# A change to a kernel

A Trainium2 kernel in raw Bass. Each change is traced through the code before it is run; then its result is given, and at the end why.

## The inputs

From the reference program:

~~~python
kernel_name = 'mk_xattn_ffn_d2_seqx_r8_a9e6c0'
~~~

The reference program's inputs, by name, type and shape:

~~~text
x: float32 [32, 128, 128]
ctx_1024: float32 [32, 120, 128]
mask_BxS2_bk0: bool [32, 120]
mask_1x1xSxS2_ik0: int32 [1, 1, 128, 120]
L0_xattn_ln_x_w: float32 [128]
L0_xattn_ln_x_b: float32 [128]
L0_xattn_ln_l_w: float32 [128]
L0_xattn_ln_l_b: float32 [128]
L0_xattn_Wq: float32 [128, 512]
L0_xattn_Wkv: float32 [128, 1024]
L0_xattn_q_scale: float32 [64]
L0_xattn_k_scale: float32 [64]
L0_xattn_Wo: float32 [512, 128]
L0_xattn_ln_o_w: float32 [128]
L0_xattn_ln_o_b: float32 [128]
L0_ffn_Wm: float32 [1536, 128]
L0_ffn_Wp: float32 [128, 1536]
L0_ffn_Wc1: float32 [32, 128]
L0_ffn_Wc2: float32 [1536, 32]
L1_xattn_w_q: float32 [128, 128]
L1_xattn_w_k: float32 [128, 128]
L1_xattn_w_v: float32 [128, 128]
L1_xattn_w_o: float32 [128, 128]
L1_ffn_g1: float32 [128]
L1_ffn_Wq: float32 [128, 128]
L1_ffn_Wdkv: float32 [128, 64]
L1_ffn_Wuk: float32 [64, 128]
L1_ffn_Wuv: float32 [64, 128]
L1_ffn_Wo: float32 [128, 128]
L1_ffn_g2: float32 [128]
L1_ffn_gate_w: float32 [128, 8]
L1_ffn_w1: float32 [8, 128, 256]
L1_ffn_w2: float32 [8, 256, 128]
~~~

## The kernel

This version passes the check below. Parts that the changes do not touch are left out, as marked.

~~~python
from contextlib import ExitStack, contextmanager
import concourse.bass as bass
from concourse import mybir
ALU = mybir.AluOpType
ACT = mybir.ActivationFunctionType
AX = mybir.AxisListType
F32 = mybir.dt.float32
BF16 = mybir.dt.bfloat16
I32 = mybir.dt.int32
U32 = mybir.dt.uint32
U8 = mybir.dt.uint8
P = 128
# ... lines 13 to 25 left out
def wait(eng, sem, value):
    if isinstance(value, int) and value <= 0:
        return
    eng.wait_ge(sem, value)
# ... lines 30 to 32 left out
    def sem(name):
        given.append(nc.alloc_semaphore(f"{phase}_{name}"))
        return given[-1]
# ... lines 36 to 38 left out
def mega_kernel(nc, x_in, ctx_in, ctxT_in, keep_in, qk_mask_in, cols_in, lnow_in, lnob_in, wq0_in, wkv0_in, wo0_in,
# ... lines 40 to 42 left out
    with ctx:
        def sb(name, shape, dt=F32, stack=ctx):
            return stack.enter_context(nc.sbuf_tensor(name, shape, dt))
# ... lines 46 to 75 left out
        router = dict(same_entry=sb("same_entry", [P, P]), earlier=sb("earlier", [P, P]), history=sb("history", [P, Q4]),
                      maskT=sb("maskT", [P, 3, P]), done=sb("done", [P, 1], I32), wc1=ffn_weights["wc1"], wc2=ffn_weights["wc2"],
                      pooledT=pooledT)
        search = search_tiles(sb)
# ... lines 80 to 84 left out
        l0_ffn(nc, "ffn", psum, X, X2, X3, *moments_of, ident, ones, ffn_weights, router, shared, True)
        attention16(nc, "l1", True, psum, X2, X2, *moments_of, ident, ident_bf, cols, l1_weights, mla_weights, shared, ctxT_in, None,
                    router, search)
# ... lines 88 to 91 left out
        moe(nc, "moe", psum, X2, X3, stats6, mean, rms, mhalf, small, ident, ones, cols, moe_weights, out, router, search)
        flag = nc.values_load(router["done"][0:1, 0:1], min_val=0, max_val=1)
        with nc.If(flag == 0):
            nc.all_engine_barrier()
            l0_ffn(nc, "ffn_again", psum, X, X2, X3, *moments_of, ident, ones, ffn_weights, router, shared, False)
# ... lines 97 to 112 left out
def there(n):
    return not isinstance(n, int) or 0 <= n < B
def l0_attention(nc, psum, X, stats6, mean, rstd, mhalf, small, ident, ident_bf, ones, cols,
# ... lines 116 to 120 left out
    with ExitStack() as sems, ExitStack() as st:
        def sb(name, shape, dt=F32):
            return st.enter_context(nc.sbuf_tensor(name, shape, dt))
        sem = sems.enter_context(signals(nc, "l0"))
# ... lines 125 to 158 left out
        with nc.Block() as block:
            @block.sync
            def _(sp):
# ... lines 162 to 170 left out
                sp.dma_start(lnow[:, :], lnow_in.broadcast_to([P, D])).then_inc(weights_loaded, 16)
                sp.dma_start(lnob[:, :], lnob_in.broadcast_to([P, D])).then_inc(weights_loaded, 16)
# ... lines 173 to 200 left out
            def _(dve):
# ... lines 202 to 219 left out
                for r in (0, 64):
                    dve.tensor_scalar(keep_row[r:r + 1, :, 0:C], keep8[r:r + 1, :].rearrange("a (b c) -> a b c", b=B), 1.0, -NEG_MAX,
                                      ALU.subtract, ALU.mult)
# ... lines 223 to 242 left out
        names = ("ln_made ln_turned kvT_made squared qT_scaled q_proj q_copied kc_proj kc_copied kl_proj kl_copied vc_proj vc_copied "
                 "vl_proj vl_copied ss_summed ss_ready norm_inverted normed qT_turned qT_copied kcT_turned kcT_copied "
                 "klT_turned klT_copied y_stats y_aggr y_var_ready y_inverted y_normed y_weighted y_biased x_added "
                 "x_stats all_scales keep_copied projected projection_taken").split()
# ... lines 247 to 251 left out
        sum_repeated, r_turned, r_copied, pv_done, out_scaled = (
            by_unit(n) for n in ("sum_repeated", "r_turned", "r_copied", "pv_done", "out_scaled"))
# ... lines 254 to 270 left out
        with nc.Block() as block:
            @block.tensor
            def _(pe):
# ... lines 274 to 292 left out
                def turn_kc(m):
                    if there(m):
                        wait(pe, s["normed"], m + 1)
                        wait(pe, s["kc_copied"], min(m + 2, B) if isinstance(m, int) else m + 2)
# ... lines 297 to 299 left out
                def turn_q(m):
                    if there(m):
                        wait(pe, s["normed"], m + 1)
                        wait(pe, s["kl_copied"], min(m + 2, B) if isinstance(m, int) else m + 2)
# ... lines 304 to 323 left out
                def scores(n, u, par):
                    if there(n):
# ... lines 326 to 331 left out
                        for r in range(2):
                            pe.matmul(psum[:, 2 * u + r, 0:2 * K], first_row[64 * r:64 * r + 64, :],
                                      keep_now[par][64 * r:64 * r + 64, :].unsqueeze(1).broadcast_to([64, 2, K]),
# ... lines 335 to 348 left out
                def turn_probs1(n, u):
                    if there(n):
# ... lines 351 to 353 left out
                        else:
                            wait(pe, out_scaled[0], n + 1)
# ... lines 356 to 381 left out
                def project(n):
                    if there(n):
                        wait(pe, out_scaled[1], n + 1)
                        for c in range(4):
                            mm = pe.matmul(psum[:, 5, 0:D], outT[:, c, :], wo[:, c, :], start=(c == 0), stop=(c == 3))
                        mm.then_inc(s["projected"], 1)
# ... lines 388 to 410 left out
            def _(act):
# ... lines 412 to 421 left out
                def make_kvT(m):
                    if there(m):
# ... lines 424 to 426 left out
                        act.activation(kvT[:, 0:C], psum[:, 6, 0:C], ACT.Identity, bias=LNX_B, scale=LNX_W)
                        act.activation(kvT[:, C:K], psum[:, 6, P:2 * P], ACT.Identity, bias=LNL_B,
# ... lines 429 to 451 left out
                def exponentials(n, u):
                    if there(n):
# ... lines 454 to 457 left out
                        for h in range(4):
                            e = act.activation(probs[u][:, h, :], psum[:, 2 * u + h // 2, (h % 2) * K:(h % 2 + 1) * K], ACT.Exp,
                                               bias=n_max[u][:, h:h + 1], accum_out=sums[u][:, h:h + 1])
# ... lines 461 to 466 left out
                def copy_sums(n, u):
                    if there(n):
                        wait(act, r_turned[u], n + 1)
                        wait(act, out_scaled[1 - u], n if u == 0 else n + 1)
                        act.copy(r_spread[:, :, :], psum[:, 4, 0:2 * P].rearrange("p (b q) -> p b q", b=2)).then_inc(r_copied[u], 1)
                def take_projection(n):
                    if there(n):
                        wait(act, s["projected"], n + 1)
# ... lines 475 to 495 left out
            def _(dve):
                def norm_inputs(m):
                    if there(m):
                        if isinstance(m, int) and m >= FIRST:
                            wait(dve, s["all_scales"], 2 * ((m - FIRST) // CHUNK + 1))
                        wait(dve, s["ln_turned"], m)
                        dve.tensor_scalar(ln_x[:, :], row(X, m), mean[:, entries(m)], rstd[:, entries(m)], ALU.subtract, ALU.mult)
                        dve.tensor_scalar(ln_c[0:C, :], row(CT[0:C], m), mean_c[0:C, entries(m)], rstd_c[0:C, entries(m)],
                                          ALU.subtract, ALU.mult).then_inc(s["ln_made"], 1)
# ... lines 505 to 530 left out
                def invert_sums(n, u):
                    if there(n):
# ... lines 533 to 537 left out
                        dve.tensor_copy(r_wide[u][:, :, :].rearrange("p (j r) w -> p j r w", r=2),
                                        r_sums[u][:, :].rearrange("p (r j) -> p j r", r=2).unsqueeze(3).broadcast_to([P, 2, 2, HD])
# ... lines 540 to 545 left out
                def scale_out(n, u):
                    if there(n):
                        wait(dve, pv_done[u], n + 1)
                        wait(dve, r_copied[u], n + 1)
                        if u == 0:
                            wait(dve, s["projected"], n)
                        dve.tensor_tensor(outT[:, 2 * u:2 * u + 2, :], psum[:, 5, 0:256].rearrange("p (b q) -> p b q", b=2),
                                          r_spread[:, :, :], ALU.mult).then_inc(out_scaled[u], 1)
# ... lines 554 to 562 left out
                def y_normalize(n):
                    if there(n):
                        wait(dve, s["y_inverted"], n + 1)
                        wait(dve, s["y_weighted"], n)
                        dve.tensor_scalar(y_norm[:, :], y[:, :], y_moment[:, 0:1], y_rstd[:, :], ALU.subtract,
# ... lines 568 to 590 left out
            def _(pool):
# ... lines 592 to 596 left out
                def norm_qk(m):
                    if there(m):
# ... lines 599 to 601 left out
                        pool.tensor_tensor(qkn[:, :, :].rearrange("p a (h d) -> p (a h) d", d=HD),
                                           qk[:, :, :].rearrange("p a (h d) -> p (a h) d", d=HD),
                                           r_norm[:, :].unsqueeze(2).broadcast_to([P, 3 * H, HD]), ALU.mult).then_inc(s["normed"], 1)
# ... lines 605 to 624 left out
                def later_scales(n):
                    if isinstance(n, int) and -2 < n <= 2:
# ... lines 627 to 643 left out
def l0_ffn(nc, phase, psum, X, X2, XN, stats6, mean, rstd, mhalf, small, ident, ones, weights, router, shared, first_only):
    with ExitStack() as sems, ExitStack() as st:
        def sb(name, shape, dt=F32):
            return st.enter_context(nc.sbuf_tensor(f"{phase}_{name}", shape, dt))
        wm, wp, wc1, wc2 = (weights[k] for k in ("wm", "wp", "wc1", "wc2"))
        same_entry, earlier, history, maskT, done, pooledT = (
            router[k] for k in ("same_entry", "earlier", "history", "maskT", "done", "pooledT"))
# ... lines 651 to 678 left out
        ffn_step(nc, phase, psum, bufs, X, X, X2, XN, stats6, mean, (rstd, small, mhalf), wm, wp, None, pooledT, ident, None, 1,
                 constants, router, shared)
# ... lines 681 to 686 left out
def make_constants(pool, router, shared, zeroed, selected):
    same_entry, earlier = router["same_entry"], router["earlier"]
    own_rows, pairs, own_slots, ONE, bias = (shared[k] for k in ("own_rows", "row_pairs", "own_slots", "ONE", "mla_bias"))
# ... lines 690 to 692 left out
    pool.memset(bias[:, 0, :], 0.0).then_inc(zeroed, 1)
# ... lines 694 to 700 left out
    pool.affine_select(out=bias[:, 0, :], in_=bias[:, 0, :], compare_op=ALU.is_ge, fill=-1e9, base=0,
# ... lines 702 to 729 left out
    for bias in (shared["l1_bias"], shared["mla_bias"]):
        for b in range(1, 4):
            for c in range(4):
                r = (c + b) % 4
                pool.wait_ge(selected, n)
                pool.tensor_copy(bias[32 * r:32 * r + 32, b, :], bias[32 * c:32 * c + 32, 0, :]).then_inc(selected, 1)
                n += 1
def moments(dve, stats6, mean, small, step):
    m_even, v_even, m_odd, v_odd = (stats6[:, :, i] for i in (1, 2, 4, 5))
    dve.tensor_tensor(small[:, 0, :], m_even, m_odd, ALU.add)
    dve.tensor_tensor(small[:, 1, :], m_even, m_odd, ALU.subtract)
# ... lines 741 to 747 left out
def entries(n, count=1):
    return slice(n, n + count) if isinstance(n, int) else bass.ds(n, count)
# ... lines 750 to 757 left out
def ffn_step(nc, phase, psum, bufs, SRC, X, X2, XN, stats6, mean, scales, wm, wp, maskT, pooledT, ident, done, step,
             constants=None, router=None, shared=None):
# ... lines 760 to 762 left out
    with ExitStack() as sems, ExitStack() as st:
        sem = sems.enter_context(signals(nc, f"{phase}_step{step}"))
# ... lines 765 to 851 left out
        if scales:
            @block.gpsimd
            def _(pool):
                inverse_roots(pool, rstd, scales[1][:, 0, :], scales[2], slice(GB, B)).then_inc(all_scales, 1)
                if constants:
                    constants(pool, router, shared, zeroed, selected)
        @block.vector
        def _(dve):
            def load_in(g):
                wait(dve, in_turned, g)
                for b in range(GB):
# ... lines 863 to 866 left out
                    else:
                        i = dve.tensor_scalar(zn[:, b, :], src, mean[:, entries(n)], rstd[:, entries(n)], ALU.subtract, ALU.mult)
                i.then_inc(in_ready, 1)
            def activate(g, f):
# ... lines 871 to 875 left out
                else:
                    active = maskT[:, f % 3, entries(g * GB + (f // 3) * B, GB)].unsqueeze(2).broadcast_to([P, GB, P])
# ... lines 878 to 920 left out
def route(nc, phase, psum, pooledT, wc1, wc2, same_entry, earlier, history, maskT, done, ident, ones, flag, step):
    with ExitStack() as sems, ExitStack() as st:
        def sb(name, shape, dt=F32):
            return st.enter_context(nc.sbuf_tensor(f"{phase}_{name}_{step}", shape, dt))
        sem = sems.enter_context(signals(nc, f"{phase}_route{step}"))
# ... lines 926 to 962 left out
        def _(pe):
            with where_not_done(pe, flag):
# ... lines 965 to 971 left out
                def total_trials(round_):
                    pe.wait_ge(counted, round_ + 2)
                    pe.matmul(psum[:, 2, 0:3], same_entry[:, :], count[:, :], start=True, stop=True).then_inc(totalled, 1)
                with pe.Fori(0, DIGITS // UNROLL) as i:
                    for k in range(UNROLL):
                        total_trials(i * UNROLL + k)
                total_trials(DIGITS)
# ... lines 979 to 991 left out
        def _(dve):
# ... lines 993 to 997 left out
            with where_not_done(dve, flag):
# ... lines 999 to 1012 left out
                def count_trials(base, trials, round_):
                    dve.tensor_tensor(trial[:, 0:trials], found[:, :].broadcast_to([P, trials]), bits[:, 0:trials],
# ... lines 1015 to 1035 left out
                then(dve.memset(bits[:, 0:1], 1))
                count_trials(at[0], 1, DIGITS)
                at[0] += 3
                then(dve.memset(digit[:, :], 0.0))
                then(dve.tensor_tensor(threshold[:, :], found[:, :].bitcast(F32), sign[:, :], ALU.mult))
                then(dve.tensor_scalar(equal[:, :], logits[:, :], threshold[:, :], None, ALU.is_equal, ALU.add, accum_out=count[:, 1:2]))
                dve.tensor_scalar(hit[:, :], logits[:, :], threshold[:, :], None, ALU.is_gt, ALU.add,
                                  accum_out=count[:, 0:1]).then_inc(counted, 1)
                dve.wait_ge(totalled, DIGITS + 3)
                dve.tensor_scalar(need[:, :], total, -1.0, float(F_ITER), ALU.mult, ALU.add)
                then(dve.tensor_copy(offset[:, :], psum[:, 3, 0:1]))
                then(dve.memset(u[:, :], 1.0))
                then(dve.tensor_tensor_scan(rank[:, :], u[:, :], equal[:, :], offset[:, :], ALU.mult, ALU.add))
                then(dve.scalar_tensor_tensor(equal[:, :], rank[:, :], need[:, :], equal[:, :], ALU.is_le, ALU.mult))
                then(dve.tensor_tensor(chosen[:, :], hit[:, :], equal[:, :], ALU.add))
                then(dve.tensor_tensor(combined[:, :], history[:, :], chosen[:, :], ALU.max))
                then(dve.tensor_tensor(hit[:, :], combined[:, :], history[:, :], ALU.subtract))
                then(dve.tensor_copy(history[:, :], combined[:, :]))
                dve.tensor_scalar(combined[:, :], hit[:, :], 1.0, None, ALU.mult, ALU.add, accum_out=count[:, 0:1]).then_inc(mask_ready, 1)
                dve.wait_ge(mask_turned, 1)
                dve.tensor_copy(maskT[:, :, :], psum[:, 5, 0:3 * P].rearrange("p (j c) -> p j c", j=3))
                then(dve.tensor_scalar(novelty[:, :], psum[:, 6, 0:1], 1.0 / (B * F_ITER), None, ALU.mult))
                then(dve.tensor_scalar(little[:, :], novelty[:, :], 0.7, None, ALU.is_lt))
                then(dve.tensor_copy(done[:, :], little[:, :]))
ROUNDS = 8
UNIT = 4.0 ** (1 - ROUNDS)
def search_tiles(sb):
# ... lines 1063 to 1069 stand in the diff
                final_count=sb("final_count", [P, 2]), offset=sb("offset", [P, 1]), need=sb("need", [P, 1]),
                novelty=sb("novelty", [P, 1]), little=sb("little", [P, 1], I32))
def first_trials(dve, t):
    for d in range(3):
        dve.memset(t["bias"][:, d:d + 1], 0.5 * UNIT - (d + 1))
    dve.memset(t["per_unit"][:, :], UNIT)
    return dve.memset(t["below4"][:, :], 2.0 * UNIT)
def run_round_steps(eng, body):
    for n in range(-2, 4):
        body(n, n % 2, n // 2)
    with eng.Fori(0, ROUNDS - 2) as i:
        body(2 * i + 4, 0, i + 2)
        body(2 * i + 5, 1, i + 2)
    for n in range(2 * ROUNDS, 2 * ROUNDS + 2):
        body(n, n % 2, n // 2)
    with eng.Fori(0, B // 2 - 3 - ROUNDS) as i:
        body(2 * i + 2 * ROUNDS + 2, 0, i + ROUNDS + 1)
        body(2 * i + 2 * ROUNDS + 3, 1, i + ROUNDS + 1)
    for n in range(B - 4, B + 2):
        body(n, n % 2, n // 2)
def attention16(nc, kind, l1, psum, XI, XO, stats6, mean, rstd, mhalf, small, ident, ident_bf, cols,
                weights, joined_from, shared, ctxT_in, moe_weights, router, search):
    H, HD = 16, 8
    K = C if l1 else P
    G1 = cols[:, 6:7]
    steps = run_round_steps if router else lambda eng, body: run_steps(eng, lambda n, par: body(n, par, None))
    with ExitStack() as sems, ExitStack() as st:
        def sb(name, shape, dt=F32):
            return st.enter_context(nc.sbuf_tensor(f"{kind}_{name}", shape, dt))
        sem = sems.enter_context(signals(nc, kind))
        wq, wk, wv, wo = (weights[k] for k in ("wq", "wk", "wv", "wo"))
        V, ONE, own_slots, joined = (shared[k] for k in ("V", "ONE", "own_slots", "joined"))
        bias = shared["l1_bias" if l1 else "mla_bias"]
# ... lines 1103 to 1108 left out
        with nc.Block() as block:
            if joined_from:
                @block.tensor
                def _(pe):
                    pe.matmul(psum[0:32, 0, 0:B], router["wc1"][:, :], router["pooledT"][:, :], start=True, stop=True).then_inc(z_done, 1)
                    pe.transpose(psum[0:LAT, 6, 0:D], joined_from["wdkv"][:, :], ident[:, :]).then_inc(w_turned, 1)
                    pe.wait_ge(z_taken, 1)
                    for q in range(4):
                        mm = pe.matmul(psum[32 * q:32 * q + 32, 1, 0:Q4], search["zr"][:, :], router["wc2"][:, q * Q4:(q + 1) * Q4],
                                       start=True, stop=True)
                    mm.then_inc(logits_done, 1)
                    pe.wait_ge(w_copied, 1)
                    pe.matmul(psum[:, 7, 0:D], shared["wdkvT"][:, :], joined_from["wk"][:, :], start=True, stop=True)
                    pe.matmul(psum[:, 7, D:2 * D], shared["wdkvT"][:, :], joined_from["wv"][:, :], start=True, stop=True).then_inc(w_joined, 1)
                    pe.wait_ge(counted_first, 1)
                    pe.matmul(psum[:, 2, 0:1], router["same_entry"][:, :], search["count"][:, 0:1], start=True, stop=True).then_inc(totalled_first, 1)
                @block.scalar
                def _(act):
                    act.wait_ge(z_done, 1)
                    act.activation(search["zr"][:, :], psum[0:32, 0, 0:B], ACT.Relu).then_inc(z_taken, 1)
                    act.wait_ge(w_turned, 1)
                    act.copy(shared["wdkvT"][:, :], psum[0:LAT, 6, 0:D]).then_inc(w_copied, 1)
                    act.wait_ge(w_joined, 1)
                    act.copy(joined[:, :, :], psum[:, 7, 0:2 * D].rearrange("p (w d) -> p w d", w=2))
            @block.vector
            def _(dve):
                moments(dve, stats6, mean, small, step)
                dve.tensor_scalar(small[:, 0, :], small[:, 3, :], LN_EPS, None, ALU.add).then_inc(var_ready, 1)
                if not l1:
                    dve.tensor_scalar(small[:, 1, :], small[:, 3, :], 1.0 + RMS_EPS, RMS_EPS * LN_EPS, ALU.mult,
                                      ALU.add).then_inc(var_ready, 1)
                if router:
                    t = search
# ... lines 1142 to 1147 stand in the diff
                    dve.tensor_scalar(t["hit"][:, :], t["logits"][:, :], 0.0, None, ALU.is_ge, ALU.add,
                                      accum_out=t["count"][:, 0:1]).then_inc(counted_first, 1)
                    dve.wait_ge(totalled_first, 1)
                    dve.tensor_scalar(t["positive"][:, :], psum[:, 2, 0:1], float(F_ITER), None, ALU.is_ge).then_inc(search_step, 1)
                    dve.wait_ge(search_step, 2)
                    dve.tensor_scalar(t["sign"][:, :], t["positive"][:, :], 2.0, -1.0, ALU.mult, ALU.add).then_inc(search_step, 1)
                    dve.tensor_scalar(t["wanted"][:, :], t["positive"][:, :], float(4 * F_ITER - 2 * F_FULL - 2),
                                      float(F_FULL - 2 * F_ITER + 2), ALU.mult, ALU.add)
                    dve.wait_ge(search_step, 3)
                    dve.tensor_scalar(t["u"][:, :], t["logits"][:, :], t["sign"][:, :], 0.0, ALU.mult, ALU.max).then_inc(search_step, 1)
                    dve.wait_ge(search_step, 4)
                    dve.tensor_scalar(t["bits"][:, :], t["u"][:, :].bitcast(I32), 15, 0xFFFF, ALU.logical_shift_right,
                                      ALU.bitwise_and).then_inc(search_step, 1)
                    dve.wait_ge(search_step, 5)
                    dve.tensor_copy(t["key"][:, :], t["bits"][:, :]).then_inc(search_step, 1)
                    dve.wait_ge(search_step, 6)
                    dve.tensor_scalar(t["bits"][:, :], t["u"][:, :].bitcast(I32), 0x7FFF, None, ALU.bitwise_and).then_inc(search_step, 1)
                    dve.wait_ge(search_step, 7)
                    dve.tensor_scalar(t["low"][:, :], t["bits"][:, :], 1.0, None, ALU.add)
            @block.gpsimd
            def _(pool):
                pool.wait_ge(var_ready, 1 if l1 else 2)
                inverse_roots(pool, rstd, small[:, 0, :], mhalf, slice(0, FIRST))
                if not l1:
                    inverse_roots(pool, scale, small[:, 1, :], mhalf, slice(0, FIRST))
        centred = sb("centred", [P, D])
        zn = sb("zn16", [P, D])
# ... lines 1175 to 1186 left out
        z_turned = sem("z_turned")
        z_copied = sem("z_copied")
        x_out_made = sem("x_out_made")
        scales_made = sem("scales_made")
        qkv_proj = sem("qkv_proj")
        q_copied = sem("q_copied")
        k_copied = sem("k_copied")
        v_copied = sem("v_copied")
        q_spread = sem("q_spread")
        scored = sem("scored")
        max_a_taken = sem("max_a_taken")
        max_b_taken = sem("max_b_taken")
        b_shifted = sem("b_shifted")
        a_exp_done = sem("a_exp_done")
        b_exp_done = sem("b_exp_done")
        turned = [sem(f"turned{g}") for g in range(4)]
        copied = [sem(f"copied{g}") for g in range(4)]
        multiplied = [sem(f"multiplied{g}") for g in range(4)]
        sums_inverted = sem("sums_inverted")
        out_scaled = sem("out_scaled")
        projected = sem("projected")
        projection_added = sem("projection_added")
        x_stats = sem("x_stats")
        c_loaded = [sem(f"c_loaded{i}") for i in range(2)]
        moe_weights_loaded = sem("moe_weights_loaded")
        tried = sem("tried")
        totalled = sem("totalled")
# ... lines 1214 to 1219 stand in the diff
            return router and (not isinstance(k, int) or 0 <= k < 2 * ROUNDS)
        def copy_input(eng, m):
            if there(m):
                wait(eng, z_turned, m + 1)
                wait(eng, qkv_proj, m)
                if l1:
                    eng.tensor_copy(zT[:, :], psum[:, 7, 0:P]).then_inc(z_copied, 1)
                else:
                    eng.tensor_scalar(zT[:, :], psum[:, 7, 0:P], G1, None, ALU.mult).then_inc(z_copied, 1)
        def copy_group(copy, eng, n, g):
            if there(n):
                wait(eng, turned[g], n + 1)
                wait(eng, multiplied[g], n)
                copy(probsT[0:K, g, :, :], psum[0:K, 4 + g % 2, :].rearrange("k (j q) -> k j q", j=4)).then_inc(copied[g], 1)
        def copy_values(copy, eng, m, par):
            if there(m):
                wait(eng, k_copied, m + 1)
                wait(eng, multiplied[3], m - 1)
                placed = V[par][0:K, :].rearrange("k (s c) -> k s c", s=4)[:, :, 0:P].rearrange("k s (t w) -> k s t w", w=32)
                copy(placed[:, :, :, 0:HD],
                     psum[0:K, 7, 3 * P:4 * P].rearrange("k (s t d) -> k s t d", s=4, d=HD)).then_inc(v_copied, 1)
        with nc.Block() as block:
            @block.tensor
            def _(pe):
                def turn_input(m):
                    if there(m):
# ... lines 1246 to 1260 left out
                def scores(n, par):
                    if there(n):
# ... lines 1263 to 1267 left out
                        for b in range(4):
                            for c in range(4):
                                rows = slice(32 * ((c + b) % 4), 32 * ((c + b) % 4) + 32)
                                pe.matmul(psum[32 * c:32 * c + 32, b, 0:4 * K], ident_bf[rows, rows],
                                          bias[rows, b, :].unsqueeze(1).broadcast_to([32, 4, K]),
                                          start=True, stop=False, skip_group_check=True)
                        for s in range(4):
                            for t in range(4):
                                mm = pe.matmul(psum[:, t, s * K:(s + 1) * K], QX[par][32 * t:32 * t + 32, s, :],
                                               kT[par][32 * t:32 * t + 32, :], start=False, stop=(s == 3),
                                               skip_group_check=True)
                        mm.then_inc(scored, 1)
                def turn_group(n, par, g):
                    if there(n):
                        wait(pe, a_exp_done if g < 2 else b_exp_done, n + 1)
                        wait(pe, copied[(g + 2) % 4], n if g < 2 else n + 1)
                        for j in range(4):
                            tr = pe.transpose(psum[0:K, 4 + g % 2, j * P:(j + 1) * P], probs[par][:, 4 * g + j, :], ident[:, :])
                        tr.then_inc(turned[g], 1)
                def multiply_v(n, par, g):
                    if there(n):
                        wait(pe, copied[g], n + 1)
                        if g == 0:
                            wait(pe, v_copied, n + 1)
                            wait(pe, projection_added, n)
                        for tile in range(4):
                            pe.matmul(psum[32 * tile:32 * tile + 32, 6, 0:P], V[par][0:K, g * P + 32 * tile:g * P + 32 * tile + 32],
                                      probsT[0:K, g, tile, :], start=(g == 0), stop=(g == 3), skip_group_check=True)
                        for tile in range(4):
                            mm = pe.matmul(psum[32 * tile:32 * tile + 32, 6, P:2 * P], ONE[0:K, 32 * g:32 * g + 32],
                                           probsT[0:K, g, tile, :], start=False, stop=(g == 3), skip_group_check=True)
                        mm.then_inc(multiplied[g], 1)
                def project(n):
# ... lines 1301 to 1323 stand in the diff
                    turn_group(n, par, 0)
                steps(pe, body)
            @block.scalar
            def _(act):
                def copy_q(m):
                    if there(m):
                        wait(act, qkv_proj, m + 1)
                        wait(act, q_spread, m)
                        act.mul(qT[:, :], psum[:, 7, P:2 * P], float(HD) ** -0.5).then_inc(q_copied, 1)
                def copy_k(m, par):
                    if there(m):
                        wait(act, qkv_proj, m + 1)
                        wait(act, scored, m - 1)
                        act.copy(kT[par][:, :], psum[:, 7, 2 * P:2 * P + K]).then_inc(k_copied, 1)
                def exp_a(n, par):
                    if there(n):
                        wait(act, max_a_taken, n + 1)
                        wait(act, turned[1], n - 1)
                        for h in range(8):
                            e = act.activation(probs[par][:, h, :], psum[:, h // 4, (h % 4) * K:(h % 4 + 1) * K], ACT.Exp,
                                               bias=n_max[par][:, h:h + 1])
                        e.then_inc(a_exp_done, 1)
                def exp_b(n, par):
                    if there(n):
                        wait(act, b_shifted, n + 1)
                        act.activation(probs[par][:, 8:16, :], probs[par][:, 8:16, :], ACT.Exp).then_inc(b_exp_done, 1)
                def try_number(k, d):
# ... lines 1351 to 1356 stand in the diff
                            c.then_inc(tried, 1)
                def body(n, par, k):
                    copy_q(n + 1)
                    copy_group(act.copy, act, n - 1, 2)
                    copy_k(n + 1, 1 - par)
                    exp_b(n, par)
                    if router and par == 1:
                        try_number(k, 1)
                    copy_group(act.copy, act, n, 0)
                    if router and par == 1:
                        try_number(k, 2)
                    exp_a(n + 1, 1 - par)
                    if router and par == 0:
                        try_number(k, 0)
                steps(act, body)
            @block.vector
            def _(dve):
                def max_a(n, par):
                    if there(n):
                        wait(dve, scored, n + 1)
                        dve.tensor_reduce(n_max[par][:, 0:8].rearrange("p (c j) -> p c j", c=2),
                                          psum[:, 0:2, 0:4 * K].rearrange("p c (j k) -> p c j k", k=K), AX.X, ALU.max,
                                          negate=True).then_inc(max_a_taken, 1)
                def max_b(n, par):
                    if there(n):
                        wait(dve, scored, n + 1)
# ... lines 1383 to 1385 left out
                def shift_b(n, par):
                    if there(n):
                        wait(dve, max_b_taken, n + 1)
                        wait(dve, turned[3], n - 1)
                        wait(dve, turned[2], n - 1)
                        dve.tensor_tensor(probs[par][:, 8:16, :].rearrange("p (c j) k -> p c j k", c=2),
                                          psum[:, 2:4, 0:4 * K].rearrange("p c (j k) -> p c j k", k=K),
                                          n_max[par][:, 8:16].rearrange("p (c j) -> p c j", c=2).unsqueeze(3).broadcast_to([P, 2, 4, K]),
                                          ALU.add).then_inc(b_shifted, 1)
                def invert_sums(n):
                    if there(n):
                        wait(dve, multiplied[3], n + 1)
                        wait(dve, out_scaled, n)
                        dve.reciprocal(r_sums[:, :], psum[:, 6, P:2 * P]).then_inc(sums_inverted, 1)
                def scale_out(n):
                    if there(n):
                        wait(dve, sums_inverted, n + 1)
                        wait(dve, projected, n)
                        dve.tensor_tensor(outT[:, :], psum[:, 6, 0:P], r_sums[:, :], ALU.mult).then_inc(out_scaled, 1)
                def add_projection(n):
                    if there(n):
                        wait(dve, projected, n + 1)
                        if not l1:
                            wait(dve, x_out_made, n + 1)
                        dve.tensor_tensor(row(XO, n), psum[:, 6, 2 * P:3 * P], row(XO, n), ALU.add).then_inc(projection_added, 1)
                def take_stats(n):
# ... lines 1412 to 1463 stand in the diff
            def _(pool):
                def centre(m):
                    if there(m):
                        wait(pool, z_made, m)
                        if not l1:
                            wait(pool, x_out_made, m)
                        pool.tensor_tensor(centred[:, :], row(XI, m), mean[:, entries(m)].broadcast_to([P, D]),
                                           ALU.subtract).then_inc(x_centred, 1)
                def norm_input(m):
                    if there(m):
                        wait(pool, x_centred, m + 1)
                        wait(pool, z_turned, m)
                        pool.tensor_tensor(zn[:, :], centred[:, :], (rstd if l1 else scale)[:, entries(m)].broadcast_to([P, D]),
                                           ALU.mult).then_inc(z_made, 1)
                def norm_output(m):
                    if there(m) and not l1:
                        wait(pool, x_centred, m + 1)
                        pool.tensor_tensor(row(XO, m), centred[:, :], rstd[:, entries(m)].broadcast_to([P, D]),
                                           ALU.mult).then_inc(x_out_made, 1)
                def spread_q(m, par):
                    if there(m):
                        wait(pool, q_copied, m + 1)
# ... lines 1486 to 1491 stand in the diff
                        inverse_roots(pool, rstd, small[:, 0, :], mhalf, some).then_inc(scales_made, 1)
                        if not l1:
                            inverse_roots(pool, scale, small[:, 1, :], mhalf, some).then_inc(scales_made, 1)
                    if isinstance(n, int) and n == 2:
                        pool.wait_ge(scales_made, 4 if l1 else 8)
                def body(n, par, k):
                    centre(n + 1)
# ... lines 1499 to 1504 stand in the diff
                @block.sync
                def _(sp):
                    for tile, src in moe_weights:
                        sp.dma_start(tile[...], src).then_inc(moe_weights_loaded, 16)
                    sp.wait_ge(moe_weights_loaded, 16 * len(moe_weights))
            if l1:
                @block.sync
                def _(sp):
                    def load(m, par):
                        wait(sp, qkv_proj, m - 1)
                        sp.dma_start(cT[par][:, :], ctxT_in[entries(m)].rearrange("a d t -> (a d) t")).then_inc(c_loaded[par], 16)
                    load(0, 0)
                    load(1, 1)
                    with sp.Fori(0, B // 2 - 1) as i:
                        load(2 * i + 2, 0)
                        load(2 * i + 3, 1)
def moe(nc, phase, psum, X2, X3, stats6, mean, rms, mhalf, small, ident, ones, cols, weights, out, router, search):
    NE, HID, HALVES = 8, 256, 2
    G2 = cols[:, 7:8]
    N = GB * P
    with ExitStack() as sems, ExitStack() as st:
        def sb(name, shape, dt=F32):
            return st.enter_context(nc.sbuf_tensor(f"{phase}_{name}", shape, dt))
        sem = sems.enter_context(signals(nc, phase))
        w1, w2, gate = (weights[k] for k in ("w1", "w2", "gate"))
        index = sb("index", [P, NE])
# ... lines 1531 to 1579 left out
        with nc.Block() as block:
            @block.tensor
            def _(pe):
# ... lines 1583 to 1611 left out
                def total_ends():
                    pe.wait_ge(ends_counted, 1)
                    pe.matmul(psum[:, 7, 0:1], router["same_entry"][:, :], search["final_count"][:, 0:1], start=True, stop=True)
                    pe.matmul(psum[:, 7, 1:2], router["earlier"][:, :], search["final_count"][:, 1:2], start=True,
                              stop=True).then_inc(ends_totalled, 1)
                def total_gain():
                    pe.wait_ge(gain_counted, 1)
                    pe.matmul(psum[:, 7, 2:3], ones[:, :], search["count"][:, 0:1], start=True, stop=True).then_inc(gain_totalled, 1)
                def body(g, par, final=False):
                    for i in range(NC_):
# ... lines 1622 to 1624 left out
                        if router and isinstance(g, int) and g == 0 and i == 9:
                            total_ends()
                        if router and final and i == 1:
# ... lines 1628 to 1670 left out
            def _(dve):
# ... lines 1672 to 1678 left out
                def choose(g):
# ... lines 1680 to 1688 left out
                    dve.tensor_tensor(margin[:, :], best[:, :, 0], best[:, :, 1], ALU.subtract).then_inc(s["margin_done"], 1)
# ... lines 1690 to 1710 left out
                def find_threshold():
                    t = search
                    i = t["ints"]
                    dve.tensor_copy(i[:, 0:1], t["high"][:, :])
                    then(dve.tensor_scalar(t["low_found"][:, :], t["below4"][:, :], -0.0625, -0.5, ALU.mult, ALU.add))
# ... lines 1716 to 1719 left out
                def count_ends():
                    t = search
# ... lines 1722 to 1726 left out
                def rank_equals():
                    t = search
# ... lines 1729 to 1732 left out
                def choose_channels():
                    t = search
                    then(dve.scalar_tensor_tensor(t["rank"][:, :], t["rank"][:, :], t["need"][:, :], t["equal"][:, :], ALU.is_le, ALU.mult))
                    then(dve.tensor_tensor(t["chosen"][:, :], t["hit"][:, :], t["rank"][:, :], ALU.add))
                def count_gain():
                    t = search
                    then(dve.tensor_tensor(t["rank"][:, :], router["history"][:, :], t["chosen"][:, :], ALU.max))
                    then(dve.tensor_tensor(t["hit"][:, :], t["rank"][:, :], router["history"][:, :], ALU.subtract))
                    dve.tensor_scalar(t["rank"][:, :], t["hit"][:, :], 1.0, None, ALU.mult, ALU.add,
                                      accum_out=t["count"][:, 0:1]).then_inc(gain_counted, 1)
                def end_or_not():
                    t = search
# ... lines 1745 to 1747 left out
                    then(dve.tensor_copy(router["done"][:, :], t["little"][:, :]))
                def body(g, par, final=False):
                    for e in range(NE):
# ... lines 1751 to 1754 left out
                        dve.tensor_tensor(prod[e % 2][:, :, :], psum[:, 5 + e % 2, :].rearrange("p (b d) -> p b d", b=GB),
                                          combine[par][:, :, e:e + 1].broadcast_to([P, GB, D]), ALU.mult).then_inc(weighted[e], 1)
# ... lines 1757 to 1762 left out
                        if router and isinstance(g, int) and g == 0:
# ... lines 1764 to 1773 left out
                        if router and final and e == 2:
# ... lines 1775 to 1850 left out
~~~

## The check

Each version is built for the chip and then run in the instruction-level simulator with its race detector on. The run must end, and the outputs must be finite and agree with the reference within bounds. A version can fail by a data race, a semaphore race, a deadlock, NaN or inf, wrong values, a read of memory that it has not written, or a refusal by the build. The simulator fills memory that was never written with NaN and refuses most reads of bytes that still belong to an earlier tile.

## Change 1, to the kernel above

~~~diff
--- before.py
+++ after.py
@@ -1063,7 +1063,7 @@
     return dict(zr=sb("zr", [32, B]), logits=sb("logits", [P, Q4]), u=sb("u", [P, Q4]), bits=sb("bits", [P, Q4], I32),
                 key=sb("key", [P, Q4]), low=sb("low", [P, Q4]), low_here=sb("low_here", [P, Q4]), above=sb("above", [P, Q4]),
                 tried=sb("tried", [P, 3, Q4], BF16), count=sb("count", [P, 3]), totals=sb("totals", [P, 12]), digit4=sb("digit4", [P, 1]),
-                offsets=sb("offsets", [P, 3]), bias=sb("trial_bias", [P, 3]), below4=sb("below4", [P, 1]), per_unit=sb("per_unit", [P, 1]),
+                offsets=sb("offsets", [P, 3]), bias=sb("trial_bias", [P, 3]), below=sb("below", [P, 1]), below4=sb("below4", [P, 1]), four=sb("four", [P, 1]), per_unit=sb("per_unit", [P, 1]),
                 positive=sb("positive", [P, 1]), sign=sb("sign", [P, 1]), wanted=sb("wanted", [P, 1]), high=sb("high", [P, 1]),
                 ints=sb("ints", [P, 4], I32), low_found=sb("low_found", [P, 1]), threshold=sb("threshold", [P, 1]),
                 hit=sb("hit", [P, Q4]), equal=sb("equal", [P, Q4]), rank=sb("rank", [P, Q4]), chosen=sb("chosen", [P, Q4]),
@@ -1142,6 +1142,7 @@
                     for d in range(3):
                         dve.memset(t["offsets"][:, d:d + 1], -(d + 1.0))
                     first_trials(dve, t)
+                    dve.memset(t["four"][:, :], 4.0)
                     dve.wait_ge(logits_done, 1)
                     dve.tensor_copy(t["logits"][:, :], psum[:, 1, 0:Q4]).then_inc(search_step, 1)
                     dve.wait_ge(search_step, 1)
@@ -1214,6 +1215,9 @@
         digit_read = sem("digit_read")
         trials_ready = sem("trials_ready")
         halved = sem("halved")
+        below_made = sem("below_made")
+        bias_made = sem("bias_made")
+        below4_made = sem("below4_made")
         def row(T, n):
             return T[:, entries(n), :].rearrange("p a d -> p (a d)")
         def round_there(k):
@@ -1301,23 +1305,22 @@
                     if there(n):
                         wait(pe, out_scaled, n + 1)
                         pe.matmul(psum[:, 6, 2 * P:3 * P], outT[:, :], wo[:, :], start=True, stop=True).then_inc(projected, 1)
-                def total_trials(k, n):
+                def total_trials(k):
                     if round_there(k):
                         wait(pe, tried, k + 1)
-                        wait(pe, out_scaled, n + 1)
                         pe.matmul(psum[:, 6, 3 * P:3 * P + 12], router["same_entry"][:, :],
                                   search["count"][:, :].unsqueeze(2).broadcast_to([P, 3, 4]), start=True, stop=True).then_inc(totalled, 1)
                 def body(n, par, k):
                     turn_group(n - 1, 1 - par, 3)
                     turn_input(n + 1)
-                    if router and par == 0:
-                        total_trials(k - 1, n - 2)
                     project(n - 2)
                     turn_group(n - 1, 1 - par, 2)
                     project_qkv(n + 1, 1 - par)
                     multiply_v(n - 1, 1 - par, 0)
                     multiply_v(n - 1, 1 - par, 1)
                     turn_group(n, par, 1)
+                    if router and par == 0:
+                        total_trials(k - 1)
                     multiply_v(n - 1, 1 - par, 2)
                     multiply_v(n - 1, 1 - par, 3)
                     scores(n + 1, 1 - par)
@@ -1351,6 +1354,8 @@
                     if round_there(k):
                         if d == 0:
                             wait(act, trials_ready, k)
+                            if isinstance(k, int) and k == ROUNDS:
+                                wait(act, halved, 4)
                         c = act.activation(search["tried"][:, d, :], search["key"][:, :], ACT.Sign, bias=search["bias"][:, d:d + 1],
                                            scale=search["per_unit"][:, :], accum_out=search["count"][:, d:d + 1])
                         if d == 2:
@@ -1412,52 +1417,39 @@
                     if there(n):
                         wait(dve, projection_added, n + 1)
                         dve.bn_stats(row(stats6, n), row(XO, n)).then_inc(x_stats, 1)
-                def read_digit(k, n):
+                def read_digit(k):
                     if round_there(k):
-                        wait(dve, projected, n + 1)
                         wait(dve, totalled, k + 1)
+                        wait(dve, below_made, k)
                         dve.tensor_scalar(search["totals"][:, :], psum[:, 6, 3 * P:3 * P + 12], search["wanted"][:, :], None, ALU.is_ge,
                                           ALU.add, accum_out=search["digit4"][:, :]).then_inc(digit_read, 1)
-                def next_trials(k):
-                    if round_there(k):
-                        t = search
-                        wait(dve, trials_ready, k)
-                        wait(dve, digit_read, k + 1)
-                        dve.tensor_scalar(t["bias"][:, :], t["offsets"][:, :], t["below4"][:, :], t["digit4"][:, :], ALU.add, ALU.subtract)
-                        dve.tensor_scalar(t["per_unit"][:, :], t["per_unit"][:, :], 4.0, None, ALU.mult)
-                        i = dve.tensor_scalar(t["below4"][:, :], t["below4"][:, :], t["digit4"][:, :], 4.0, ALU.subtract, ALU.mult)
-                        if isinstance(k, int) and k == ROUNDS - 1:
-                            i.then_inc(halved, 1)
-                            second_half()
-                        else:
-                            i.then_inc(trials_ready, 1)
                 def second_half():
                     t = search
+                    dve.wait_ge(trials_ready, ROUNDS)
+                    dve.tensor_scalar(t["high"][:, :], t["below4"][:, :], -0.0625, 0.5, ALU.mult, ALU.add).then_inc(halved, 1)
                     dve.wait_ge(halved, 1)
-                    dve.tensor_scalar(t["high"][:, :], t["below4"][:, :], -0.0625, 0.5, ALU.mult, ALU.add).then_inc(halved, 1)
-                    dve.wait_ge(halved, 2)
                     dve.scalar_tensor_tensor(t["low_here"][:, :], t["key"][:, :], t["high"][:, :], t["low"][:, :], ALU.is_equal,
                                              ALU.mult).then_inc(halved, 1)
                     dve.tensor_scalar(t["above"][:, :], t["key"][:, :], t["high"][:, :], 65536.0, ALU.is_gt, ALU.mult).then_inc(halved, 1)
-                    dve.wait_ge(halved, 4)
+                    dve.wait_ge(halved, 3)
                     dve.tensor_tensor(t["key"][:, :], t["low_here"][:, :], t["above"][:, :], ALU.add)
-                    first_trials(dve, t).then_inc(trials_ready, 1)
+                    first_trials(dve, t).then_inc(halved, 1)
                 def body(n, par, k):
                     copy_input(dve, n + 1)
                     copy_group(dve.tensor_copy, dve, n - 1, 3)
-                    if router and par == 0:
-                        read_digit(k - 1, n - 2)
                     add_projection(n - 2)
                     max_b(n, par)
                     take_stats(n - 2)
-                    if router and par == 0:
-                        next_trials(k - 1)
                     shift_b(n, par)
                     copy_group(dve.tensor_copy, dve, n, 1)
                     copy_values(dve.tensor_copy, dve, n + 1, 1 - par)
                     invert_sums(n - 1)
+                    if router and par == 0:
+                        read_digit(k - 1)
                     scale_out(n - 1)
                     max_a(n + 1, 1 - par)
+                    if router and par == 0 and isinstance(k, int) and k == ROUNDS:
+                        second_half()
                 steps(dve, body)
                 dve.wait_ge(x_stats, B)
             @block.gpsimd
@@ -1486,6 +1478,20 @@
                         wait(pool, scored, m - 1)
                         pool.tensor_tensor(QX[par][:, :, :], qT[:, :].unsqueeze(1).broadcast_to([P, 4, P]),
                                            own_slots[:, :].unsqueeze(2).broadcast_to([P, 4, P]), ALU.mult).then_inc(q_spread, 1)
+                def next_trials(k):
+                    if round_there(k):
+                        t = search
+                        wait(pool, digit_read, k + 1)
+                        wait(pool, trials_ready, k)
+                        if isinstance(k, int) and k == ROUNDS:
+                            wait(pool, halved, 4)
+                        pool.tensor_tensor(t["below"][:, :], t["below4"][:, :], t["digit4"][:, :], ALU.subtract).then_inc(below_made, 1)
+                        wait(pool, below_made, k + 1)
+                        pool.tensor_tensor(t["bias"][:, :], t["offsets"][:, :], t["below"][:, :].broadcast_to([P, 3]), ALU.add).then_inc(bias_made, 1)
+                        wait(pool, bias_made, k + 1)
+                        pool.tensor_tensor(t["below4"][:, :], t["below"][:, :], t["four"][:, :], ALU.mult).then_inc(below4_made, 1)
+                        wait(pool, below4_made, k + 1)
+                        pool.tensor_tensor(t["per_unit"][:, :], t["per_unit"][:, :], t["four"][:, :], ALU.mult).then_inc(trials_ready, 1)
                 def later_scales(n):
                     if isinstance(n, int) and n < 2:
                         some = slice(FIRST + 7 * (n + 2), FIRST + 7 * (n + 3))
@@ -1499,6 +1505,8 @@
                     norm_output(n + 1)
                     norm_input(n + 1)
                     spread_q(n + 1, 1 - par)
+                    if router and par == 0:
+                        next_trials(k - 1)
                     later_scales(n)
                 steps(pool, body)
             if moe_weights:
~~~

### Trace

1. The diff, hunk by hunk.
 - `search_tiles`: adds `below` and `four`, both [P,1] fp32 in SBUF.
 - Opening vector block: `dve.memset(t["four"][:, :], 4.0)`.
 - Semaphores: `below_made`, `bias_made`, `below4_made`.
 - Tensor: `total_trials` loses `wait(pe, out_scaled, n + 1)` and moves from before `project(n - 2)` to between `multiply_v(n-1, ·, 1)` and `multiply_v(n-1, ·, 2)`. It writes PSUM bank 6, columns 384 to 395.
 - Scalar: `try_number` waits `halved` 4 at k == 8.
 - Vector: `read_digit` moves between `invert_sums(n - 1)` and `scale_out(n - 1)`. It drops its `projected` wait and gains `below_made` k. `next_trials` leaves this engine, and `second_half` moves to the end of the body at k == 8 with `halved` renumbered.
 - Pool: new `next_trials` of four `tensor_tensor` operations, after `spread_q`.

2. New names first. `four` is written in the first block, before the block in which Pool reads it, beside `first_trials` and `offsets`, which cross the same boundary. `below` is written by Pool's first operation, and its reader follows `wait(pool, below_made, k + 1)`. All Pool operands are SBUF fp32, so the ban on GpSimd touching PSUM is respected. The growth is 8 bytes of data per partition.

3. Rounds. `run_round_steps` gives n = -2..3 (k = -1..1), a loop with k = 2..7, then n = 16, 17 with k = 8 as an integer, then a loop starting at k = 9, then the tail. Round r is tried at n = 2r and 2r+1, and is totalled, read and advanced at n = 2r+2. At n = 2 this is round 0; at n = 16 it is round 7.

4. Does Pool's chain order its own reads and writes? For r = 0: `digit_read` 1, `below` made, wait 1, `bias`, wait 1, `below4`, wait 1, `per_unit` with `trials_ready` 1. The next `read_digit(1)` waits `below_made` 1 before overwriting `digit4`, so the old digit has been read. Scalar's reads of `bias` and `per_unit` for round r precede `tried` r+1, then `totalled`, then `digit_read`, then Pool's writes. That closes.

5. The half-way point. After r = 7, `trials_ready` is 8. `second_half` waits for that, then `halved` counts 1 (`high`), 2 (`low_here`), 3 (`above`) and 4 (last memset of `first_trials`). Waits are 1 and 3 on Vector and 4 on Scalar, and Vector alone increments. `below4` at that point holds (below4 − digit4)·4, the same value as before. Scalar waits `trials_ready` 8 and `halved` 4 before round 8.

6. Pool's `if isinstance(k, int) and k == ROUNDS` is asked of r = k − 1. For r = 8, n is 18, inside the second loop, where k is an expression, so the wait is never emitted. Does that leave `below4` unordered? Pool waits `digit_read` 9, incremented by `read_digit(8)`, which waits `totalled` 9, hence `tried` 9, and Scalar's round 8 began only after `halved` 4. The order holds without the line.

7. Deadlock at n = 16? Vector in `second_half` needs Pool's `next_trials(7)`, which needs `read_digit(7)`, earlier in Vector's same body. That needs `totalled` 8, hence `tried` 8, issued at Scalar's n = 15. `invert_sums(15)` needs `multiplied[3]` 16, which Tensor issues after `total_trials(7)`. Scalar's `exp_a(17)` needs `max_a(17)`, which Vector issues before `second_half`. No cycle is seen.

8. Bank 6 between engines at n = 2. `multiply_v(1, ·, 0)` waits `projection_added` 1, so Vector's uses for entry 0 are over. Vector next touches the bank in `invert_sums(1)`, after `multiplied[3]` 2, which Tensor increments later than the totals. `read_digit(0)` follows it on Vector, and the next bank 6 write, `project(1)` at n = 3, waits `out_scaled` 2, incremented after `read_digit(0)`. The lost `out_scaled` wait therefore leaves no Tensor and Vector collision.

9. Bank 6 among Tensor's own matmuls at n = 2. The issue order is now g = 0, g = 1, totals, g = 2, g = 3. The value matmul uses `start=(g == 0)`, and the denominators into columns P to 2P use `start=False` for every g, so both rely on the bits left by g = 0. The total is `psum[:, 6, 3 * P:3 * P + 12]` with `start=True` over 128 partitions. Does its start reach columns 0 to 255? The Trainium skill's PSUM page states that a first matmul clears the written bits of the whole 2 KiB bank on every quadrant its output touches, keeping the data, and that a later matmul without the flag overwrites where the bit is clear. All four quadrants of bank 6 are cleared, so yes.

10. Consequence. At g = 2 the value and denominator matmuls find their bits clear and overwrite columns 0 to 255 in all four quadrants, discarding the sums of g = 0 and 1. Then g = 3 adds to g = 2 only. In the old position the total stood before `multiply_v(n-1, ·, 0)`, with no group open in the bank, so its clearing was harmless.

11. What values follow? `copy_values` fills only `[:, :, :, 0:HD]`, 8 columns of each 32-wide slot, so each g supplies 8 of a tile's 32 rows. `ONE[0:K, 32 * g:32 * g + 32]` selects a separate block for each g. Its fill is left out, but one denominator per head calls for ones only in that group's 8 columns. With g = 0 and 1 lost, those heads' rows hold numerator 0 and denominator 0. `dve.reciprocal(r_sums[:, :], psum[:, 6, P:2 * P])` gives inf there, and `scale_out` multiplies 0 by inf, giving NaN in `outT`. `project(1)` spreads it over the row, and `add_projection` puts it into `XO`.

12. Might a group check object first? The total has no `skip_group_check`, while the open groups carry it. How that check treats groups that opted out is not shown; the Trainium skill says the chip raises no error. This remains a lesser possibility.

13. Weighing: the round hand-over between Pool, Vector and Scalar holds, and bank 6 is ordered between engines. The `start=True` total inside an open accumulation in bank 6 is certain on every schedule, first at n = 2. The forecast is lost partial sums, with zero denominators turning into inf and NaN. Finite wrong values come second, should the unseen fill of `ONE` keep the sums nonzero, and a group check third.

Verdict before the run: it produces NaN or inf (chance of passing: 4 in 100).

### Result

The version produced NaN or inf.

~~~text
NonfiniteError: l1_r_sums has 8192 nonfinite elements, 50%
~~~

## Trying a fix

Steps 9 to 11 found this fault. The message's `l1_r_sums` is the [P, P] reciprocal of the denominators, 16384 elements. Its 8192 nonfinite ones, 50%, match 64 of 128 rows: the heads of g = 0 and 1. The total must not clear their bits.

~~~diff
--- before.py
+++ after.py
@@ -1310,5 +1310,6 @@
                         wait(pe, tried, k + 1)
                         pe.matmul(psum[:, 6, 3 * P:3 * P + 12], router["same_entry"][:, :],
-                                  search["count"][:, :].unsqueeze(2).broadcast_to([P, 3, 4]), start=True, stop=True).then_inc(totalled, 1)
+                                   search["count"][:, :].unsqueeze(2).broadcast_to([P, 3, 4]), start=False, stop=True,
+                                   skip_group_check=True).then_inc(totalled, 1)
                 def body(n, par, k):
                     turn_group(n - 1, 1 - par, 3)
~~~

The starting matmuls of g = 0 cover all four quadrants, so the bits of columns 384 to 395 are clear when the total comes. Without `start` it overwrites those columns and leaves columns 0 to 255 accumulating. Every round follows a new g = 0, so no old total is added. `skip_group_check` matches the denominators' matmuls, which use the same idiom. The remaining risk is a hidden ordering fault in the hand-over to Pool, though its chain closes when traced. Chance of passing: 90 in 100.

The patched version passed the check.

The run confirms that the total may stay between g = 1 and g = 2 once it no longer starts a group; the patched version was not run on a chip. The patch cures the fault and gives up neither the new place nor the dropped `out_scaled` wait. The total now relies on the clear that g = 0 makes. That the lost rows are the heads of g = 0 and 1 rests on the left-out fill of `ONE`.

## Why change 1 failed

The deciding rule is that of step 9, from the PSUM page: a start clears the written bits of the whole bank on each quadrant touched, and a write without the flag overwrites where a bit is clear and adds where it is set.

By the skill page a chip would lose the same sums, with no error (not run).

The trace in hindsight. The forecast was right. Steps 9 and 10 decided it, and they hold. Step 11 rested on the left-out fill of `ONE`, and on an unprinted layout of `V`; the reported share supports it, since two of four groups were lost. The report names the reciprocal's output, the place where step 11 put the inf. Step 12's doubt is settled: no group check objected to the total inside the open groups. Steps 4 to 8, on the Pool hand-over, the half-way point and the order between engines in bank 6, are supported by the patched version, which passes with those lines and the total's new place unchanged.

To carry over. When a `start=True` matmul is moved, list every accumulation group open in that PSUM bank on the same quadrants at its new place; disjoint columns do not protect a group still waiting for `start=False` matmuls.
